# A change to a kernel

A Trainium2 kernel in raw Bass. Each change is traced through the code before it is run; then its result is given, and at the end why.

## The inputs

From the reference program:

~~~python
kernel_name = 'mk_hybrid_d1_jaxref_r8_11f4c0'
~~~

The reference program's inputs, by name, type and shape:

~~~text
L0_attn_a_x: float32 [1, 2048, 128]
L0_attn_a_qkv_w: float32 [384, 128]
L0_attn_a_qkv_b: float32 [384]
L0_attn_a_kn_g: float32 [8]
L0_attn_a_kn_b: float32 [8]
L0_attn_a_vn_g: float32 [8]
L0_attn_a_vn_b: float32 [8]
L0_attn_a_temperature: float32 [16, 1, 1]
L0_attn_a_attn_bias: float32 [16, 8, 8]
L0_attn_a_p1_w: float32 [128, 128]
L0_attn_a_p1_b: float32 [128]
L0_attn_a_p2_w: float32 [128, 128]
L0_attn_a_p2_b: float32 [128]
L0_attn_b_W_w: float32 [3072, 128]
L0_attn_b_W_b: float32 [3072]
L0_attn_b_out_w: float32 [128, 1024]
L0_attn_b_out_b: float32 [128]
L0_ffn_w_gate: int32 [384, 128]
L0_ffn_w_up: int32 [384, 128]
L0_ffn_w_down: int32 [128, 384]
~~~

## The kernel

This version passes the check below.

~~~python
import math
from contextlib import ExitStack
import concourse.bass as bass
from concourse import mybir
F32 = mybir.dt.float32
F32R = mybir.dt.float32r
F16 = mybir.dt.float16
I32 = mybir.dt.int32
ALU = mybir.AluOpType
ACT = mybir.ActivationFunctionType
AX = mybir.AxisListType.X
P = 128
EPS = 1e-5
BLK = 512
DH = 64
HD = 8
VW = 2 * DH + 1
LAG = 3
RING = 4
P_SCALE = math.log(32.0)
V_LIMIT = 2.0 ** 13
PAIR = 64
HEAD = 32
ROT = 6
MAX_FROM = 5
SIDE = 3
SHIFT_AT = 29
def aux_jobs(p, last):
    v, parity = p % HEAD, (p // HEAD + 1) % 2
    jobs = []
    for b in range(4):
        if p % PAIR == (HEAD + 8 * b + 12) % PAIR:
            jobs.append(("turn", b))
        if p % PAIR == (HEAD + 8 * b + 13) % PAIR:
            jobs.append(("out", b))
    if last and p >= HEAD:
        return jobs
    if v < 2:
        jobs += [("proj", parity, 2 * v), ("proj", parity, 2 * v + 1)]
    if MAX_FROM <= v < SHIFT_AT:
        n = sum(SIDE - len(aux_jobs(p - v + u + PAIR, True)) for u in range(MAX_FROM, v))
        jobs += [("max", parity, k) for k in range(n, min(64, n + SIDE - len(jobs)))]
    if v == SHIFT_AT:
        jobs.append(("shift", parity))
    return jobs
def max_operands(n):
    return (n // 2, n % 2) if n < 16 else (8 + (n - 16) // 2, n % 2) if n < 32 else ((n - 32) // 2, 2 + n % 2)
def low_on_dve(p, last):
    if last and HEAD <= p:
        return p % 3 == 1
    return p % HEAD in (3, 30)
def block_program(nc, a):
    T = a["xT"].shape[1]
    C = P
    NT, NB = T // P, T // BLK
    H2 = a["wkq"].shape[0]
    NP = H2 // 2
    FH = a["wd"].shape[0] // P
    assert T == 2048 and a["xT"].shape[0] == C and H2 * DH == 1024 and FH == 3
    with ExitStack() as ctx:
        def sb(name, shape, dt=F32):
            return ctx.enter_context(nc.sbuf_tensor(name, shape, dt))
        def sem(name):
            return ctx.enter_context(nc.semaphore(name))
        ps = ctx.enter_context(nc.psum_tensor("ps", [P, 8, BLK], F32))
        s_ps = ps[:, 0:4, :].rearrange("p (r k) n -> p r k n", r=2)
        o_ps = ps[:, 4:6, :]
        aux_ps = ps[:, 6:8, :]
        xT = sb("xT_sb", [P, T])
        xnT = sb("xnT", [P, T])
        consts = sb("consts", [P, 4, P])
        ident, centre, mean, first_row = (consts[:, i, :] for i in range(4))
        columns = sb("columns", [P, 5 + HD + 8])
        bq, p1b, p2b, out_b, temp = (columns[:, i:i + 1] for i in range(5))
        kv_bias8, v_bias = columns[:, 5:5 + HD], columns[:, 5 + HD:]
        eps = sb("eps", [P, 1])
        k1 = [sb(f"k1_{i}", [P, T], F32R) for i in range(2)]
        k2 = [sb(f"k2_{i}", [P, T], F32R) for i in range(2)]
        q1 = [sb(f"q1_{i}", [P, T], F32R) for i in range(2)]
        q2 = [sb(f"q2_{i}", [P, T], F32R) for i in range(2)]
        v_flat = sb("v_all", [P, H2 * NT * VW], F16)
        v_all = v_flat[:].rearrange("p (h t v) -> p h t v", h=H2, t=NT)
        v_head = [sb(f"v_head{i}", [P, NT, VW], F16) for i in range(2)]
        wkq = [sb(f"wkq{i}", [P, P]) for i in range(2)]
        bkq = [sb(f"bkq{i}", [P, 1]) for i in range(2)]
        wo = sb("wo_pair", [P, C])
        unscale = sb("unscale", [P, 1])
        p32 = sb("p32", [P, RING, 2 * BLK])
        p_hi = sb("p_hi", [P, RING, 2 * BLK], F16)
        p_lo = sb("p_lo", [P, RING, 2 * BLK], F16)
        maxes = sb("maxes", [P, NT, NB])
        row_max = sb("row_max", [P, NT])
        neg_max = sb("neg_max", [P, NT])
        shift = sb("shift", [NT, P], F32R)
        rden = sb("rden", [P, 2, 2])
        o_low = sb("o_low", [P, 2, 2, DH])
        o_sb = sb("o_sb", [P, NT, 2 * DH])
        oT = sb("oT", [P, BLK])
        v_unscale = sb("v_unscale", [P, NP])
        y_bias = sb("y_bias", [P, 1])
        v_norm = sb("v_norm", [P, NP])
        v_pow = sb("v_pow", [P, NP])
        v_scale = sb("v_scale", [P, NP])
        wgu = sb("wgu", [P, 2 * FH, P])
        wd = sb("wd", [P, FH, P])
        room = v_flat[:].bitcast(F32)
        at = [0]
        def carve(n):
            at[0] += n
            assert at[0] <= room.shape[1]
            return room[:, at[0] - n:at[0]]
        kv = carve(NT * 256).rearrange("p (t n) -> p t n", n=256)
        kv_sq = carve(2048).rearrange("p (r n) -> p r n", r=2)
        qT, attT, hT = carve(T), carve(T), carve(T)
        w_a = carve(5 * P)
        rows = carve(4 * HD + 256)
        gb8 = rows[:, 0:4 * HD].rearrange("p (s n) -> p s n", n=HD)
        wkv, wkv_b = w_a[:, 0:256], rows[:, 4 * HD:]
        wq, p1w, p2w = (w_a[:, 256 + i * P:256 + (i + 1) * P] for i in range(3))
        wkv_mean = carve(64)
        mask = carve(P)
        gamma, beta = carve(256), carve(256)
        kv_rstd = carve(4 * 128).rearrange("p (u n) -> p u n", u=4)
        kv_bd, kv_bias = carve(P), carve(P)
        ff_room = room[:, 0:6 * BLK + 2 * BLK]
        ff_h = ff_room[:, 0:6 * BLK].rearrange("p (r n) -> p r n", r=6)
        ff_s = ff_room[:, 6 * BLK:8 * BLK].rearrange("p (r n) -> p r n", r=2)
        wv = p_hi[:].rearrange("p r n -> p (r n)").bitcast(F32)[:, 0:1024].rearrange("p (j c) -> p j c", c=C)
        wv_sq = p_hi[:].rearrange("p r n -> p (r n)").bitcast(F32)[:, 1024:2048].rearrange("p (j c) -> p j c", c=C)
        ints = p_lo[:].rearrange("p r n -> p (r n)").bitcast(I32)[:, 0:3 * FH * P].rearrange("p (j c) -> p j c", c=P)
        wvT = o_sb[:].rearrange("p t n -> p (t n)")[:, 0:1024]
        woT = o_sb[:].rearrange("p t n -> p (t n)")[:, 1024:2048].rearrange("p (j c) -> p j c", c=C)
        ln_sq = p32[:, :, 0:BLK]
        ln_std = p32[:, 0, BLK:2 * BLK]
        v32 = p32[:].rearrange("p r n -> p (r n)").rearrange("p (s n) -> p s n", n=BLK)
        def f32(ap):
            return ap.bitcast(F32)
        x_in = [sem(f"x_in{b}") for b in range(NB)]
        const_in, a_in, ff_in, vw_in, bias_in = (
            sem(n) for n in ("const_in", "a_in", "ff_in", "vw_in", "bias_in"))
        dve_step = sem("dve_step")
        centred, squared, averaged, rooted, inverted, spread_std, normed = (
            sem(n) for n in ("centred", "squared", "averaged", "rooted", "inverted", "spread_std", "normed"))
        kv_done, kv_moved, kv_squared, kv_summed, kv_rooted, kv_scaled, kv_gamma, kv_ready = (
            sem(n) for n in ("kv_done", "kv_moved", "kv_squared", "kv_summed", "kv_rooted", "kv_scaled",
                             "kv_gamma", "kv_ready"))
        zeros_done = sem("zeros_done")
        gamma_ready, q_done, q_moved, kvprod_done, kv_bd_ready = (
            sem(n) for n in ("gamma_ready", "q_done", "q_moved", "kvprod_done", "kv_bd_ready"))
        att_done, att_moved, p1_done, gelu_done, p2_done, x_new = (
            sem(n) for n in ("att_done", "att_moved", "p1_done", "gelu_done", "p2_done", "x_new"))
        ff_ready, gu_done, silu_done, h_done, down_done = (
            sem(n) for n in ("ff_ready", "gu_done", "silu_done", "h_done", "down_done"))
        v_summed, v_rooted, wv_scaled, wv_turned, wv_ready, v_done, v_moved, v_lo_done, ones_done = (
            sem(n) for n in ("v_summed", "v_rooted", "wv_scaled", "wv_turned", "wv_ready", "v_done",
                             "v_moved", "v_lo_done", "ones_done"))
        w_in = [sem(f"w_in{i}") for i in range(2)]
        v_in = [sem(f"v_in{i}") for i in range(2)]
        wo_in = sem("wo_in")
        kq_split = sem("kq_split")
        spread_hi = sem("spread_hi")
        spread_lo = [sem(f"spread_lo{i}") for i in range(2)]
        shift_ready, shift_in = sem("shift_ready"), sem("shift_in")
        neg_max_ready = sem("neg_max_ready")
        aux_done, aux_used = sem("aux_done"), sem("aux_used")
        scores_done, exp_done, hi_done = sem("scores_done"), sem("exp_done"), sem("hi_done")
        lo_pool, lo_dve = sem("lo_pool"), sem("lo_dve")
        pv_done, o_read, o_used = sem("pv_done"), sem("o_read"), sem("o_used")
        stored = sem("stored")
        AUX_PAIR = sum(len(aux_jobs(p, False)) for p in range(ROT, ROT + PAIR))
        def first_jobs(p):
            return [j for j in aux_jobs(p, False) if j[0] in ("proj", "max", "shift")]
        PROLOGUE = [j for p in range(ROT) for j in first_jobs(p)]
        AUX_FIRST = NB + 4 * NT + 1
        assert AUX_PAIR % 2 == 0
        def aux_before(p, last, first=False):
            if first:
                return AUX_FIRST + sum(len(first_jobs(q)) for q in range(p))
            return AUX_FIRST + len(PROLOGUE) + sum(len(aux_jobs(q, last)) for q in range(ROT, p))
        def low_count(p, last, dve):
            return sum(low_on_dve(q % PAIR, last) == dve for q in range(p + 1))
        LOW_PAIR = {dve: low_count(PAIR - 1, False, dve) for dve in (True, False)}
        block = ctx.enter_context(nc.Block())
        @block.sync
        def _(sp):
            for b in range(NB):
                sp.dma_start(xT[:, b * BLK:(b + 1) * BLK], a["xT"][:, b * BLK:(b + 1) * BLK]).then_inc(x_in[b], 16)
            sp.dma_start(w_a, a["w_a"]).then_inc(a_in, 16)
            sp.dma_start(rows, a["rows"].rearrange("(o n) -> o n", o=1).broadcast_to([P, 4 * HD + 256])
                         ).then_inc(a_in, 16)
            sp.dma_start(mask, a["mask"]).then_inc(a_in, 16)
            def load_w(i, n):
                sp.dma_start(wkq[i][:], a["wkq"][bass.ds(n, 1), :, :].rearrange("o c m -> (o c) m")
                             ).then_inc(w_in[i], 16)
                sp.dma_start(bkq[i][:], a["bkq"][bass.ds(n, 1), :].rearrange("o (m u) -> (o m) u", u=1)
                             ).then_inc(w_in[i], 16)
            def load_v(i, n):
                sp.dma_start(v_head[i][:].rearrange("p t v -> p (t v)"),
                             v_all[:, bass.ds(n, 1), :, :].rearrange("p o t v -> p (o t v)")).then_inc(v_in[i], 16)
            def load_wo(g):
                sp.dma_start(wo[:], a["woT"][bass.ds(g * P, P), :]).then_inc(wo_in, 16)
                sp.dma_start(unscale[:], v_unscale[:, bass.ds(g, 1)]).then_inc(wo_in, 16)
            def spread(i, n, half):
                cols = slice(half * T // 2, (half + 1) * T // 2)
                sp.wait_ge(kq_split, n * 2 + half + 1)
                sp.dma_start(f32(q1[i][0:DH, cols]), f32(k1[i][DH:P, cols])).then_inc(spread_hi, 16)
                sp.dma_start(f32(q1[i][DH:P, cols]), f32(k1[i][DH:P, cols])).then_inc(spread_hi, 16)
                sp.dma_start(f32(k2[i][DH:P, cols]), f32(k1[i][0:DH, cols])).then_inc(spread_hi, 16)
                sp.wait_ge(spread_hi, n * 96 + half * 48 + 48)
                sp.dma_start(f32(k1[i][DH:P, cols]), f32(q2[i][0:DH, cols])).then_inc(spread_lo[half], 16)
            def place_shift(i, n):
                sp.wait_ge(shift_ready, n + 1)
                for half in range(2):
                    sp.wait_ge(spread_lo[half], n * 16 + 16)
                sp.dma_start(f32(q2[i][0:1, :]).rearrange("o (t n) -> o t n", t=NT), f32(shift[:])).then_inc(shift_in, 16)
            load_w(0, 0)
            load_w(1, 1)
            for half in range(2):
                spread(0, 0, half)
            sp.wait_ge(v_lo_done, 2 * NT)
            sp.wait_ge(ones_done, 3)
            load_v(0, 0)
            load_v(1, 1)
            load_wo(0)
            place_shift(0, 0)
            for half in range(2):
                spread(1, 1, half)
            def pair_moves(g, last):
                if not last:
                    load_w(0, g * 2 + 2)
                place_shift(1, g * 2 + 1)
                if last:
                    return
                for half in range(2):
                    spread(0, g * 2 + 2, half)
                load_w(1, g * 2 + 3)
                sp.wait_ge(pv_done, g * PAIR + HEAD)
                load_v(0, g * 2 + 2)
                place_shift(0, g * 2 + 2)
                for half in range(2):
                    spread(1, g * 2 + 3, half)
                sp.wait_ge(pv_done, g * PAIR + PAIR)
                load_v(1, g * 2 + 3)
                sp.wait_ge(aux_used, g * AUX_PAIR + aux_before(ROT + PAIR, False))
                load_wo(g + 1)
            with sp.Fori(0, NP - 1) as g:
                pair_moves(g, False)
            pair_moves(NP - 1, True)
            for b in range(NB):
                sp.wait_ge(x_new, 2 * NB + b + 1)
                sp.dma_start(a["out"][:, b * BLK:(b + 1) * BLK], xT[:, b * BLK:(b + 1) * BLK]).then_inc(stored, 16)
            sp.wait_ge(stored, 16 * NB)
        @block.tensor
        def _(pe):
            def cols(b):
                return slice(b * BLK, (b + 1) * BLK)
            def layernorm(k, x_ready):
                def average(b):
                    pe.wait_ge(squared, NB * k + b + 1)
                    pe.matmul(ps[32 * b:32 * b + 32, 7, :], mean[:, 0:32], ln_sq[:, b, :], start=True, stop=True
                              ).then_inc(averaged, 1)
                for b in range(NB):
                    pe.wait_ge(*x_ready(b))
                    pe.matmul(ps[:, b, :], centre, xT[:, cols(b)], start=True, stop=True).then_inc(centred, 1)
                    if b:
                        average(b - 1)
                average(NB - 1)
                pe.wait_ge(inverted, k + 1)
                for b in range(NB):
                    pe.matmul(ps[:, 4 + b, :], first_row[32 * b:32 * b + 32, :], ln_std[32 * b:32 * b + 32, :],
                              start=True, stop=True).then_inc(spread_std, 1)
            def swiglu(f, k):
                n = NB * FH
                def down(b):
                    pe.wait_ge(h_done, n * f + FH * (b + 1))
                    for j in range(FH):
                        last = pe.matmul(ps[:, b, :], wd[:, j, :], ff_h[:, (b % 2) * FH + j, :],
                                         start=(j == 0), stop=(j == FH - 1))
                    last.then_inc(down_done, 1)
                for i in range(n):
                    b, j = divmod(i, FH)
                    pe.wait_ge(normed, NB * k + (2 if i == 0 else NB))
                    if i >= 2:
                        pe.wait_ge(h_done, n * f + i - 1)
                    bank = 4 + 2 * (i % 2)
                    pe.matmul(ps[:, bank, :], wgu[:, j, :], xnT[:, cols(b)], start=True, stop=True)
                    pe.matmul(ps[:, bank + 1, :], wgu[:, FH + j, :], xnT[:, cols(b)], start=True, stop=True
                              ).then_inc(gu_done, 1)
                    if j == 1 and b:
                        down(b - 1)
                down(NB - 1)
            pe.wait_ge(const_in, 16)
            layernorm(0, lambda b: (x_in[b], 16))
            pe.wait_ge(gamma_ready, 1)
            for u in range(4):
                pe.wait_ge(normed, 2 if u == 0 else NB)
                for t in range(4 * u, 4 * u + 4):
                    last = pe.matmul(ps[:, t // 2, (t % 2) * 256:(t % 2) * 256 + 256], xnT[:, t * P:(t + 1) * P],
                                     wkv, start=True, stop=True, skip_group_check=True)
                last.then_inc(kv_done, 1)
            for b in range(NB):
                pe.wait_ge(kv_moved, b // 2 + 1)
                pe.matmul(ps[:, b, :], wq, xnT[:, cols(b)], start=True, stop=True).then_inc(q_done, 1)
            pe.wait_ge(kv_moved, 4)
            pe.wait_ge(wv_scaled, 1)
            for j in range(NP):
                pe.transpose(ps[:, 5 + j // 4, (j % 4) * P:(j % 4 + 1) * P], wv[:, j, :], ident)
            pe.wait_ge(bias_in, 32)
            for j in range(NP):
                last = pe.matmul(ps[:, 7, 0:1], woT[:, j, :], v_bias[:, j:j + 1], start=(j == 0), stop=(j == NP - 1))
            last.then_inc(wv_turned, 1)
            for t in range(NT):
                pe.wait_ge(kv_ready, t // 4 + 1)
                last = pe.matmul(ps[:, 4, 0:P], kv[:, t, 0:P], kv[:, t, P:2 * P], start=(t == 0), stop=(t == NT - 1))
            last.then_inc(kvprod_done, 1)
            pe.wait_ge(kv_bd_ready, 1)
            pe.wait_ge(wv_ready, 1)
            for s in range(NB + 2):
                if s < NB:
                    pe.wait_ge(q_moved, s + 1)
                    pe.matmul(ps[:, s, :], kv_bd, qT[:, cols(s)], start=True, stop=True).then_inc(att_done, 1)
                if 1 <= s <= NB:
                    pe.wait_ge(att_moved, s)
                    pe.matmul(ps[:, 3 + s, :], p1w, attT[:, cols(s - 1)], start=True, stop=True).then_inc(p1_done, 1)
                if s >= 2:
                    pe.wait_ge(gelu_done, s - 1)
                    pe.matmul(ps[:, s - 2, :], p2w, hT[:, cols(s - 2)], start=True, stop=True).then_inc(p2_done, 1)
            layernorm(1, lambda b: (x_new, b + 1))
            pe.wait_ge(ff_ready, 1)
            swiglu(0, 1)
            layernorm(2, lambda b: (x_new, NB + b + 1))
            def aux(job, bank):
                out = aux_ps[:, bank, :]
                kind, i = job[0], job[1]
                if kind == "proj":
                    return pe.matmul(out, wkq[i][:], xnT[:, cols(job[2])], start=True, stop=True)
                if kind == "max":
                    t, kb = max_operands(job[2])
                    return pe.matmul(out, q1[i][:, t * P:(t + 1) * P], k1[i][:, cols(kb)], start=True, stop=True)
                if kind == "shift":
                    return pe.transpose(out[0:NT, 0:P], neg_max[:], ident)
                if kind == "turn":
                    for t in range(4):
                        last = pe.transpose(out[:, t * P:(t + 1) * P], o_sb[:, 4 * i + t, :], ident)
                    return last
                return pe.matmul(out, wo[:], oT[:], start=True, stop=True)
            def scores(p, kt):
                i, (qb, kp) = p // HEAD % 2, divmod(p % HEAD, 8)
                k = slice((2 * kp + kt) * P, (2 * kp + kt + 1) * P)
                out = s_ps[:, p % 2, kt, :]
                pe.matmul(out, k1[i][:, k], q1[i][:, cols(qb)], start=True, stop=False)
                last = pe.matmul(out, k2[i][:, k], q2[i][:, cols(qb)], start=False, stop=True)
                if kt == 1:
                    last.then_inc(scores_done, 1)
            def times_v(p):
                i, v = p // HEAD % 2, p % HEAD
                for kt in range(2):
                    k = 2 * (v % 8) + kt
                    for t in range(4):
                        at0 = (t % 2) * VW
                        w = slice(kt * BLK + t * P, kt * BLK + (t + 1) * P)
                        pe.matmul(o_ps[:, t // 2, at0:at0 + VW], p_hi[:, p % RING, w], v_head[i][:, k, :],
                                  start=(k == 0 and t % 2 == 0), stop=False, skip_group_check=True)
                        last = pe.matmul(o_ps[:, t // 2, at0:at0 + DH + 1], p_lo[:, p % RING, w],
                                         v_head[i][:, k, 0:DH + 1], start=False, stop=(k == NT - 1),
                                         skip_group_check=True)
                last.then_inc(pv_done, 1)
            pe.wait_ge(normed, 3 * NB)
            pe.wait_ge(w_in[0], 32)
            for b in range(NB):
                if b >= 2:
                    pe.wait_ge(aux_used, b - 1)
                aux(("proj", 0, b), b % 2).then_inc(aux_done, 1)
            def first_max(n):
                if n == 0:
                    pe.wait_ge(spread_lo[0], 16)
                if n == 16:
                    pe.wait_ge(spread_lo[1], 16)
                pe.wait_ge(aux_used, NB + n - 1)
                aux(("max", 0, n), n % 2).then_inc(aux_done, 1)
            AHEAD = 10
            for i in range(2 * NT):
                t, half = divmod(i, 2)
                if i >= 4:
                    pe.wait_ge(v_moved, i - 3)
                pe.matmul(ps[:, i % 4, :], xnT[:, t * P:(t + 1) * P], wvT[:, half * BLK:(half + 1) * BLK],
                          start=True, stop=True).then_inc(v_done, 1)
                for n in range(3 * (i - AHEAD), min(3 * (i - AHEAD) + 3, 4 * NT)):
                    if n >= 0:
                        first_max(n)
            pe.wait_ge(neg_max_ready, 1)
            pe.wait_ge(aux_used, NB + 4 * NT - 1)
            aux(("shift", 0), (NB + 4 * NT) % 2).then_inc(aux_done, 1)
            def tick(g, p, last, first=False):
                c = g * PAIR + p
                n = g * 2 + p // HEAD
                jobs = first_jobs(p) if first else aux_jobs(p, last)
                done = aux_before(p, last, first)
                def side(k):
                    if k >= len(jobs):
                        return
                    job, m = jobs[k], done + k if first else g * AUX_PAIR + done + k
                    if job[0] == "proj" and job[2] == 0:
                        pe.wait_ge(w_in[job[1]], (g + (p // HEAD + 1) // 2) * 32 + 32)
                    for half in range(2):
                        if job[0] == "max" and job[2] == 16 * half:
                            pe.wait_ge(spread_lo[half], (n + 1) * 16 + 16)
                    if job[0] == "shift":
                        pe.wait_ge(neg_max_ready, n + 2)
                    if job[0] == "turn":
                        pe.wait_ge(o_used, g * 8 + 5 + job[1])
                    if job[0] == "out" and job[1] == 0:
                        pe.wait_ge(wo_in, g * 32 + 32)
                    pe.wait_ge(aux_used, m if job[0] == "out" else m - 1)
                    aux(job, (done + k) % 2).then_inc(aux_done, 1)
                side(0)
                if not (last and p >= PAIR):
                    if p % HEAD == 0:
                        pe.wait_ge(shift_in, n * 16 + 16)
                    if first and p < 2:
                        pe.wait_ge(v_moved, 2 * NT)
                    else:
                        pe.wait_ge(hi_done, c - 1)
                    scores(p, 0)
                    side(1)
                    scores(p, 1)
                else:
                    side(1)
                side(2)
                q = p - LAG
                with_v = not (first and q < 0) and not (last and q >= PAIR)
                if with_v:
                    if q % HEAD == 0:
                        pe.wait_ge(v_in[q // HEAD % 2], (g + q // PAIR) * 16 + 16)
                    if q % 8 == 0 and not (first and q == 0):
                        pe.wait_ge(o_read, g * 8 + q // 8)
                    owner = low_on_dve(q % PAIR, last)
                    pe.wait_ge(lo_dve if owner else lo_pool, g * LOW_PAIR[owner] + low_count(q, last, owner))
                    times_v(q)
                assert len(jobs) <= 3
            for p in range(ROT):
                tick(0, p, False, first=True)
            with pe.Fori(0, NP - 1) as g:
                for p in range(ROT, ROT + PAIR):
                    tick(g, p, False)
            for p in range(ROT, ROT + PAIR):
                tick(NP - 1, p, True)
            layernorm(3, lambda b: (aux_used, (NP - 1) * AUX_PAIR + aux_before(ROT + PAIR, True)))
            swiglu(1, 3)
        @block.scalar
        def _(act):
            act.dma_start(consts[:], a["consts"]).then_inc(const_in, 16)
            act.dma_start(wv, a["wv"].rearrange("(j p) c -> p j c", p=P)).then_inc(vw_in, 16)
            act.dma_start(columns[:], a["columns"]).then_inc(bias_in, 16)
            act.dma_start(ints[:, 0:2 * FH, :], a["wgu"]).then_inc(ff_in, 16)
            act.dma_start(ints[:, 2 * FH:3 * FH, :], a["wd"].rearrange("(j p) d -> p j d", p=P)).then_inc(ff_in, 16)
            act.dma_start(woT, a["woT"].rearrange("(j p) d -> p j d", p=P)).then_inc(bias_in, 16)
            def cols(b):
                return slice(b * BLK, (b + 1) * BLK)
            def layernorm(k):
                for b in range(NB):
                    act.wait_ge(centred, NB * k + b + 1)
                    nc.scalar.activation(ln_sq[:, b, :], ps[:, b, :], ACT.Square).then_inc(squared, 1)
                act.wait_ge(averaged, NB * k + NB)
                if k == 0:
                    act.wait_ge(ff_ready, 1)
                nc.scalar.activation(ln_std, ps[:, 7, :], ACT.Sqrt, bias=eps[:]).then_inc(rooted, 1)
            def swiglu(f):
                n = NB * FH
                for i in range(n):
                    act.wait_ge(gu_done, n * f + i + 1)
                    if i >= 2:
                        act.wait_ge(h_done, n * f + i - 1)
                    nc.scalar.activation(ff_s[:, i % 2, :], ps[:, 4 + 2 * (i % 2), :], ACT.Silu).then_inc(silu_done, 1)
            act.wait_ge(v_summed, 1)
            nc.scalar.activation(v_norm[:], v_norm[:], ACT.Sqrt, scale=float(C)).then_inc(v_rooted, 1)
            layernorm(0)
            for u in range(4):
                act.wait_ge(kv_moved, u + 1)
                if u >= 2:
                    act.wait_ge(kv_summed, u - 1)
                nc.scalar.activation(kv_sq[:, u % 2, :], kv[:, 4 * u:4 * u + 4, :].rearrange("p t n -> p (t n)"),
                                     ACT.Square).then_inc(kv_squared, 1)
                act.wait_ge(q_done, u + 1)
                nc.scalar.activation(qT[:, cols(u)], ps[:, u, :], ACT.Identity, bias=bq).then_inc(q_moved, 1)
                act.wait_ge(kv_summed, u + 1)
                nc.scalar.activation(kv_rstd[:, u, :], kv_rstd[:, u, :], ACT.Sqrt, bias=eps[:], scale=1.0 / HD
                                     ).then_inc(kv_rooted, 1)
            for b in range(NB):
                act.wait_ge(p1_done, b + 1)
                nc.scalar.activation(hT[:, cols(b)], ps[:, 4 + b, :], ACT.Gelu, bias=p1b).then_inc(gelu_done, 1)
            layernorm(1)
            swiglu(0)
            layernorm(2)
            act.wait_ge(normed, 3 * NB)
            for i in range(2 * NT):
                t, half = divmod(i, 2)
                act.wait_ge(v_done, i + 1)
                nc.scalar.activation(v_all[:, half * 8:half * 8 + 8, t, 0:DH],
                                     ps[:, i % 4, :].rearrange("p (h d) -> p h d", d=DH), ACT.Copy)
                if i >= 8:
                    act.wait_ge(v_lo_done, i - 7)
                nc.scalar.activation(v32[:, i % 8, :], ps[:, i % 4, :], ACT.Copy).then_inc(v_moved, 1)
            def tick(g, p, last, first=False):
                c = g * PAIR + p
                src = s_ps[:, p % 2, :, :].rearrange("p k n -> p (k n)")
                act.wait_ge(scores_done, c + 1)
                if not (first and p < RING):
                    q = p - RING
                    owner = low_on_dve(q % PAIR, last)
                    act.wait_ge(lo_dve if owner else lo_pool, g * LOW_PAIR[owner] + low_count(q, last, owner))
                nc.scalar.activation(p32[:, p % RING, :], src, ACT.Exp, scale=DH ** -0.5).then_inc(exp_done, 1)
                if not (first and p < RING):
                    act.wait_ge(pv_done, c - RING + 1)
                nc.scalar.activation(p_hi[:, p % RING, :], src, ACT.Exp, scale=DH ** -0.5).then_inc(hi_done, 1)
            act.wait_ge(v_lo_done, 2 * NT)
            for p in range(ROT):
                tick(0, p, False, first=True)
            with act.Fori(0, NP - 1) as g:
                for p in range(ROT, ROT + PAIR):
                    tick(g, p, False)
            for p in range(ROT, PAIR):
                tick(NP - 1, p, True)
            layernorm(3)
            swiglu(1)
        @block.vector
        def _(dve):
            steps = {"n": 0, "g": None, "per": 0}
            def step_wait(k):
                steps["n"] += k
                dve.wait_ge(dve_step, steps["n"] if steps["g"] is None else steps["g"] * steps["per"] + steps["n"])
            def link(ins):
                ins.then_inc(dve_step, 1)
                step_wait(1)
            def cols(b):
                return slice(b * BLK, (b + 1) * BLK)
            def layernorm(k):
                for b in range(NB):
                    dve.wait_ge(squared, NB * k + b + 1)
                    nc.vector.tensor_copy(xnT[:, cols(b)], ps[:, b, :]).then_inc(dve_step, 1)
                dve.wait_ge(rooted, k + 1)
                nc.vector.reciprocal(ln_std, ln_std).then_inc(inverted, 1)
                step_wait(NB)
                for b in range(NB):
                    dve.wait_ge(spread_std, NB * k + b + 1)
                    nc.vector.tensor_tensor(xnT[:, cols(b)], ps[:, 4 + b, :], xnT[:, cols(b)], ALU.mult
                                            ).then_inc(normed, 1)
            def swiglu(f):
                n = NB * FH
                def down(b):
                    dve.wait_ge(down_done, NB * f + b + 1)
                    nc.vector.tensor_tensor(xT[:, cols(b)], ps[:, b, :], xT[:, cols(b)], ALU.add
                                            ).then_inc(x_new, 1)
                for i in range(n):
                    b, j = divmod(i, FH)
                    dve.wait_ge(silu_done, n * f + i + 1)
                    if b >= 2 and j == 0:
                        dve.wait_ge(down_done, NB * f + b - 1)
                    nc.vector.tensor_tensor(ff_h[:, (b % 2) * FH + j, :], ps[:, 5 + 2 * (i % 2), :], ff_s[:, i % 2, :],
                                            ALU.mult).then_inc(h_done, 1)
                    if j == 2 and b:
                        down(b - 1)
                down(NB - 1)
            nc.vector.memset(eps[:], EPS)
            dve.wait_ge(vw_in, 16)
            link(nc.vector.tensor_tensor(wv_sq, wv, wv, ALU.mult))
            nc.vector.tensor_reduce(v_norm[:], wv_sq, AX, ALU.add).then_inc(v_summed, 1)
            dve.wait_ge(ff_in, 32)
            nc.vector.tensor_scalar(wgu[:], ints[:, 0:2 * FH, :], 1.0 / 127.0, None, ALU.mult)
            nc.vector.tensor_scalar(wd[:], ints[:, 2 * FH:3 * FH, :], 1.0 / 127.0, None, ALU.mult
                                    ).then_inc(ff_ready, 1)
            dve.wait_ge(v_rooted, 1)
            link(nc.vector.tensor_scalar(v_norm[:], v_norm[:], 1e-30, None, ALU.max))
            link(nc.vector.tensor_scalar(v_pow[:].bitcast(I32), v_norm[:].bitcast(I32), 0x7F800000, None,
                                         ALU.bitwise_and))
            nc.vector.tensor_scalar(v_unscale[:], v_pow[:], 1.0 / V_LIMIT, None, ALU.mult)
            link(nc.vector.reciprocal(v_scale[:], v_pow[:]))
            link(nc.vector.tensor_scalar(v_scale[:], v_scale[:], V_LIMIT, None, ALU.mult))
            nc.vector.tensor_tensor(wv, wv, v_scale[:].unsqueeze(2).broadcast_to([P, NP, C]), ALU.mult
                                    ).then_inc(wv_scaled, 1)
            dve.wait_ge(a_in, 48)
            for w in (wkv, wkv_b):
                w8 = w.rearrange("p (h d) -> p h d", d=HD)
                link(nc.vector.tensor_reduce(wkv_mean[:, 0:32], w8, AX, ALU.add))
                link(nc.vector.scalar_tensor_tensor(w8, wkv_mean[:, 0:32].unsqueeze(2).broadcast_to([P, 32, HD]),
                                                    -1.0 / HD, w8, ALU.mult, ALU.add))
            for s in range(2):
                for dst, i in ((gamma, s), (beta, 2 + s)):
                    last = nc.vector.tensor_copy(dst[:, s * C:(s + 1) * C].rearrange("p (h d) -> p h d", d=HD),
                                                 gb8[:, i, :].unsqueeze(1).broadcast_to([P, C // HD, HD]))
            last.then_inc(gamma_ready, 1)
            dve.wait_ge(bias_in, 32)
            nc.vector.tensor_tensor(kv_bias.rearrange("p (h e) -> p h e", e=HD),
                                    mask.rearrange("p (h e) -> p h e", e=HD),
                                    kv_bias8.unsqueeze(1).broadcast_to([P, C // HD, HD]), ALU.mult)
            link(nc.vector.tensor_scalar(temp, temp, 1.0 / T, None, ALU.mult))
            layernorm(0)
            def kv_move(u):
                dve.wait_ge(kv_done, u + 1)
                nc.vector.tensor_tensor(kv[:, 4 * u:4 * u + 4, :],
                                        ps[:, 2 * u:2 * u + 2, :].rearrange("p b (t n) -> p (b t) n", n=256),
                                        wkv_b.unsqueeze(1).broadcast_to([P, 4, 256]), ALU.add
                                        ).then_inc(kv_moved, 1)
            def groups(u):
                return kv[:, 4 * u:4 * u + 4, :].rearrange("p t (h d) -> p (t h) d", d=HD)
            def kv_sum(u):
                dve.wait_ge(kv_squared, u + 1)
                nc.vector.tensor_reduce(kv_rstd[:, u, :], kv_sq[:, u % 2, :].rearrange("p (g d) -> p g d", d=HD),
                                        AX, ALU.add).then_inc(kv_summed, 1)
            def kv_norm(u):
                dve.wait_ge(kv_rooted, u + 1)
                link(nc.vector.reciprocal(kv_rstd[:, u, :], kv_rstd[:, u, :]))
                nc.vector.tensor_tensor(groups(u), groups(u),
                                        kv_rstd[:, u, :].unsqueeze(2).broadcast_to([P, 128, HD]), ALU.mult
                                        ).then_inc(kv_scaled, 1)
            kv_move(0)
            kv_move(1)
            kv_sum(0)
            kv_norm(0)
            kv_move(2)
            kv_move(3)
            for u in range(1, 4):
                kv_sum(u)
                kv_norm(u)
            dve.wait_ge(wv_turned, 1)
            nc.vector.tensor_copy(wvT.rearrange("p (b n) -> p b n", b=2), ps[:, 5:7, :])
            nc.vector.tensor_scalar(y_bias[:], ps[:, 7, 0:1], out_b[:], None, ALU.add).then_inc(wv_ready, 1)
            dve.wait_ge(kvprod_done, 1)
            link(nc.vector.scalar_tensor_tensor(kv_bd, ps[:, 4, 0:P], temp, mask, ALU.mult, ALU.mult))
            nc.vector.tensor_tensor(kv_bd, kv_bd, kv_bias, ALU.add).then_inc(kv_bd_ready, 1)
            def att_move(b):
                dve.wait_ge(att_done, b + 1)
                nc.vector.tensor_tensor(attT[:, cols(b)], ps[:, b, :], xnT[:, cols(b)], ALU.add).then_inc(att_moved, 1)
            def a_out(b):
                link(nc.vector.tensor_tensor(xT[:, cols(b)], xT[:, cols(b)], xnT[:, cols(b)], ALU.add))
                dve.wait_ge(p2_done, b + 1)
                nc.vector.scalar_tensor_tensor(xT[:, cols(b)], ps[:, b, :], p2b, xT[:, cols(b)], ALU.add, ALU.add
                                               ).then_inc(x_new, 1)
            for b in range(NB):
                att_move(b)
            for b in range(NB):
                a_out(b)
            layernorm(1)
            swiglu(0)
            layernorm(2)
            link(nc.vector.tensor_scalar(xT[:], xT[:], y_bias[:], None, ALU.add))
            def take(job, bank, m, n):
                dve.wait_ge(aux_done, m + 1)
                src = aux_ps[:, bank, :]
                kind, i = job[0], job[1]
                if kind == "proj":
                    b = job[2]
                    link(nc.vector.tensor_scalar(k1[i][:, cols(b)], src, bkq[i][:], None, ALU.add))
                    if b % 2:
                        nc.vector.scalar_tensor_tensor(q2[i][:, cols(b)], src, bkq[i][:], f32(k1[i][:, cols(b)]),
                                                       ALU.add, ALU.subtract).then_inc(aux_used, 1)
                        dve.wait_ge(aux_used, m + 1)
                        dve.sem_inc(kq_split)
                    else:
                        nc.vector.scalar_tensor_tensor(q2[i][:, cols(b)], src, bkq[i][:], f32(k1[i][:, cols(b)]),
                                                       ALU.add, ALU.subtract).then_inc(aux_used, 1)
                elif kind == "max":
                    t, kb = max_operands(job[2])
                    ins = nc.vector.tensor_reduce(maxes[:, t, kb:kb + 1], src, AX, ALU.max).then_inc(aux_used, 1)
                    if job[2] == 4 * NT - 1:
                        dve.wait_ge(aux_used, m + 1)
                        link(nc.vector.tensor_reduce(row_max[:], maxes[:], AX, ALU.max))
                        nc.vector.tensor_scalar(neg_max[:], row_max[:], -1.0, P_SCALE * DH ** 0.5, ALU.mult, ALU.add
                                                ).then_inc(neg_max_ready, 1)
                elif kind == "shift":
                    if not (isinstance(n, int) and n < 0):
                        dve.wait_ge(shift_in, n * 16 + 16)
                    nc.vector.tensor_copy(shift[:], src[0:NT, 0:P]).then_inc(aux_used, 1)
                    dve.wait_ge(aux_used, m + 1)
                    dve.sem_inc(shift_ready)
                elif kind == "turn":
                    nc.vector.tensor_scalar(oT[:], src, unscale[:], None, ALU.mult).then_inc(aux_used, 1)
                else:
                    nc.vector.tensor_tensor(xT[:, cols(job[1])], src, xT[:, cols(job[1])], ALU.add
                                            ).then_inc(aux_used, 1)
            dve.wait_ge(w_in[0], 32)
            for b in range(NB):
                take(("proj", 0, b), b % 2, b, -1)
            for n in range(4 * NT):
                take(("max", 0, n), n % 2, NB + n, -1)
            take(("shift", 0), (NB + 4 * NT) % 2, NB + 4 * NT, -1)
            def low(g, p, last):
                c = g * PAIR + p
                dve.wait_ge(hi_done, c + 1)
                if not (isinstance(c, int) and c < RING):
                    dve.wait_ge(pv_done, c - RING + 1)
                nc.vector.tensor_tensor(p_lo[:, p % RING, :], p32[:, p % RING, :], p_hi[:, p % RING, :], ALU.subtract
                                        ).then_inc(lo_dve, 1)
            def o_move(g, q):
                o4 = o_ps[:, :, 0:2 * VW].rearrange("p b (t v) -> p b t v", v=VW)
                qb, i = q // 8 % 4, q // HEAD % 2
                dst = o_sb[:, 4 * qb:4 * qb + 4, i * DH:(i + 1) * DH].rearrange("p (b t) d -> p b t d", b=2)
                dve.wait_ge(pv_done, g * PAIR + q + 1)
                nc.vector.tensor_copy(o_low[:], o4[:, :, :, DH + 1:VW]).then_inc(dve_step, 1)
                nc.vector.reciprocal(rden[:].unsqueeze(3), o4[:, :, :, DH:DH + 1]).then_inc(dve_step, 1)
                step_wait(1)
                nc.vector.tensor_tensor(o_low[:], o4[:, :, :, 0:DH], o_low[:], ALU.add).then_inc(o_read, 1)
                dve.wait_ge(o_read, g * 8 + q // 8 + 1)
                step_wait(1)
                nc.vector.tensor_tensor(dst, o_low[:], rden[:].unsqueeze(3).broadcast_to([P, 2, 2, DH]), ALU.mult
                                        ).then_inc(o_used, 1)
            def tick(g, p, last, first=False):
                jobs = first_jobs(p) if first else aux_jobs(p, last)
                done = aux_before(p, last, first)
                for k, job in enumerate(jobs):
                    m = done + k if first else g * AUX_PAIR + done + k
                    take(job, (done + k) % 2, m, g * 2 + p // HEAD)
                if p and low_on_dve((p - 1) % PAIR, last) and not (last and p - 1 >= PAIR):
                    low(g, p - 1, last)
                q = p - LAG
                if q >= 0 and q % 8 == 7 and not (last and q >= PAIR):
                    o_move(g, q)
            for p in range(ROT):
                tick(0, p, False, first=True)
            steps["per"] = 8 + 2 * 8 + 2
            with dve.Fori(0, NP - 1) as g:
                steps["g"], before = g, steps["n"]
                for p in range(ROT, ROT + PAIR):
                    tick(g, p, False)
                assert steps["n"] - before == steps["per"], steps["n"] - before
            steps["g"], steps["n"] = None, before + (NP - 1) * steps["per"]
            for p in range(ROT, ROT + PAIR):
                tick(NP - 1, p, True)
            layernorm(3)
            swiglu(1)
        @block.gpsimd
        def _(pool):
            for i in range(2):
                nc.gpsimd.memset(k2[i][0:DH, :].bitcast(F32), 0.0).then_inc(zeros_done, 1)
            for i in range(2):
                pool.wait_ge(zeros_done, i + 1)
                nc.gpsimd.memset(k2[i][0:1, :].bitcast(F32), 1.0).then_inc(ones_done, 1)
            for u in range(4):
                kv_u = kv[:, 4 * u:4 * u + 4, :]
                pool.wait_ge(kv_scaled, u + 1)
                nc.gpsimd.tensor_tensor(kv_u, kv_u, gamma.unsqueeze(1).broadcast_to([P, 4, 256]), ALU.mult
                                        ).then_inc(kv_gamma, 1)
                pool.wait_ge(kv_gamma, u + 1)
                nc.gpsimd.tensor_tensor(kv_u, kv_u, beta.unsqueeze(1).broadcast_to([P, 4, 256]), ALU.add
                                        ).then_inc(kv_ready, 1)
            pool.wait_ge(x_new, 2 * NB)
            nc.gpsimd.memset(v_all[:, :, :, DH:DH + 1], 1.0).then_inc(ones_done, 1)
            for i in range(2 * NT):
                t, half = divmod(i, 2)
                heads = slice(half * 8, half * 8 + 8)
                pool.wait_ge(v_moved, i + 1)
                nc.gpsimd.tensor_tensor(v_all[:, heads, t, DH + 1:VW],
                                        v32[:, i % 8, :].rearrange("p (h d) -> p h d", d=DH),
                                        v_all[:, heads, t, 0:DH], ALU.subtract).then_inc(v_lo_done, 1)
            def tick(g, p, last, first=False):
                if low_on_dve(p % PAIR, last):
                    return
                c = g * PAIR + p
                pool.wait_ge(hi_done, c + 1)
                if not (first and p < RING):
                    pool.wait_ge(pv_done, c - RING + 1)
                nc.gpsimd.tensor_tensor(p_lo[:, p % RING, :], p32[:, p % RING, :], p_hi[:, p % RING, :], ALU.subtract
                                        ).then_inc(lo_pool, 1)
            for p in range(ROT):
                tick(0, p, False, first=True)
            with pool.Fori(0, NP - 1) as g:
                for p in range(ROT, ROT + PAIR):
                    tick(g, p, False)
            for p in range(ROT, PAIR):
                tick(NP - 1, p, True)
def kernel(**inputs):
    import numpy as np
    import concourse.bacc as bacc
    from concourse.bass_utils import run_bass_kernel_spmd as run
    x = {k.replace("L0_", ""): np.asarray(v) for k, v in inputs.items()}
    C, T, H2, H = 128, x["attn_a_x"].shape[1], 16, 16
    W, bW = x["attn_b_W_w"], x["attn_b_W_b"]
    D = H2 * DH
    by_head = lambda w: w.reshape(H2, DH, *w.shape[1:])
    eye = np.eye(C, dtype=np.float32)
    first_row = np.zeros((C, C), np.float32)
    first_row[::32] = 1.0
    arrays = {
        "xT": x["attn_a_x"][0].T,
        "w_a": np.concatenate([x["attn_a_qkv_w"][C:], x["attn_a_qkv_w"][:C], x["attn_a_p1_w"], x["attn_a_p2_w"]]).T,
        "rows": np.concatenate([x["attn_a_kn_g"], x["attn_a_vn_g"], x["attn_a_kn_b"], x["attn_a_vn_b"],
                                x["attn_a_qkv_b"][C:]]),
        "columns": np.concatenate([
            np.stack([x["attn_a_qkv_b"][:C], x["attn_a_p1_b"], x["attn_a_p2_b"], x["attn_b_out_b"],
                      np.repeat(x["attn_a_temperature"].reshape(-1), C // H)], axis=1),
            x["attn_a_attn_bias"].reshape(C, C // H), bW[2 * D:].reshape(D // C, C).T], axis=1),
        "wkq": np.concatenate([by_head(W[D:2 * D]), by_head(W[0:D])], axis=1).transpose(0, 2, 1),
        "bkq": np.concatenate([by_head(bW[D:2 * D]), by_head(bW[0:D])], axis=1),
        "wv": W[2 * D:], "woT": x["attn_b_out_w"].T,
        "wgu": np.concatenate([x["ffn_w_gate"], x["ffn_w_up"]]).reshape(-1, C, C).transpose(2, 0, 1),
        "wd": x["ffn_w_down"].T,
        "consts": np.stack([eye, eye - np.float32(1.0 / C), np.full((C, C), 1.0 / C, np.float32), first_row], axis=1),
        "mask": np.kron(np.eye(H, dtype=np.float32), np.ones((C // H, C // H), np.float32)),
    }
    nc = bacc.Bacc("TRN2", target_bir_lowering=False, num_devices=1)
    maps, args = {}, {}
    for name, v in arrays.items():
        v = np.ascontiguousarray(v)
        maps[f"in_{name}"] = v
        args[name] = nc.dram_tensor(f"in_{name}", v.shape, mybir.dt.from_np(v.dtype), kind="ExternalInput").ap()
    args["out"] = nc.dram_tensor("out_xT", (C, T), F32, kind="ExternalOutput").ap()
    block_program(nc, args)
    r = run(nc, [maps], core_ids=[0])
    return np.ascontiguousarray(np.asarray(r.results[0]["out_xT"]).T).reshape(1, T, C)
~~~

## The check

Each version is built for the chip and then run in the instruction-level simulator with its race detector on. The run must end, and the outputs must be finite and agree with the reference within bounds. A version can fail by a data race, a semaphore race, a deadlock, NaN or inf, wrong values, a read of memory that it has not written, or a refusal by the build. The simulator fills memory that was never written with NaN and refuses most reads of bytes that still belong to an earlier tile.

## Change 1, to the kernel above

~~~diff
--- before.py
+++ after.py
@@ -93,7 +93,7 @@
         neg_max = sb("neg_max", [P, NT])
         shift = sb("shift", [NT, P], F32R)
         rden = sb("rden", [P, 2, 2])
-        o_low = sb("o_low", [P, 2, 2, DH])
+        o_raw = sb("o_raw", [P, 2, 2, VW])
         o_sb = sb("o_sb", [P, NT, 2 * DH])
         oT = sb("oT", [P, BLK])
         v_unscale = sb("v_unscale", [P, NP])
@@ -408,7 +408,7 @@
                     if job[0] == "shift":
                         pe.wait_ge(neg_max_ready, n + 2)
                     if job[0] == "turn":
-                        pe.wait_ge(o_used, g * 8 + 5 + job[1])
+                        pe.wait_ge(o_used, g * 8 + 6 + job[1])
                     if job[0] == "out" and job[1] == 0:
                         pe.wait_ge(wo_in, g * 32 + 32)
                     pe.wait_ge(aux_used, m if job[0] == "out" else m - 1)
@@ -503,23 +503,31 @@
                 nc.scalar.activation(v32[:, i % 8, :], ps[:, i % 4, :], ACT.Copy).then_inc(v_moved, 1)
             def tick(g, p, last, first=False):
                 c = g * PAIR + p
-                src = s_ps[:, p % 2, :, :].rearrange("p k n -> p (k n)")
-                act.wait_ge(scores_done, c + 1)
-                if not (first and p < RING):
-                    q = p - RING
-                    owner = low_on_dve(q % PAIR, last)
-                    act.wait_ge(lo_dve if owner else lo_pool, g * LOW_PAIR[owner] + low_count(q, last, owner))
-                nc.scalar.activation(p32[:, p % RING, :], src, ACT.Exp, scale=DH ** -0.5).then_inc(exp_done, 1)
-                if not (first and p < RING):
-                    act.wait_ge(pv_done, c - RING + 1)
-                nc.scalar.activation(p_hi[:, p % RING, :], src, ACT.Exp, scale=DH ** -0.5).then_inc(hi_done, 1)
+                q = p - LAG
+                if not (last and p >= PAIR):
+                    src = s_ps[:, p % 2, :, :].rearrange("p k n -> p (k n)")
+                    act.wait_ge(scores_done, c + 1)
+                    if not (first and p < RING):
+                        r = p - RING
+                        owner = low_on_dve(r % PAIR, last)
+                        act.wait_ge(lo_dve if owner else lo_pool, g * LOW_PAIR[owner] + low_count(r, last, owner))
+                    nc.scalar.activation(p32[:, p % RING, :], src, ACT.Exp, scale=DH ** -0.5).then_inc(exp_done, 1)
+                if q >= 0 and q % 8 == 7 and not (last and q >= PAIR):
+                    act.wait_ge(pv_done, g * PAIR + q + 1)
+                    act.wait_ge(o_used, g * 8 + q // 8 + 1)
+                    nc.scalar.activation(o_raw[:], o_ps[:, :, 0:2 * VW].rearrange("p b (t v) -> p b t v", v=VW),
+                                         ACT.Copy).then_inc(o_read, 1)
+                if not (last and p >= PAIR):
+                    if not (first and p < RING):
+                        act.wait_ge(pv_done, c - RING + 1)
+                    nc.scalar.activation(p_hi[:, p % RING, :], src, ACT.Exp, scale=DH ** -0.5).then_inc(hi_done, 1)
             act.wait_ge(v_lo_done, 2 * NT)
             for p in range(ROT):
                 tick(0, p, False, first=True)
             with act.Fori(0, NP - 1) as g:
                 for p in range(ROT, ROT + PAIR):
                     tick(g, p, False)
-            for p in range(ROT, PAIR):
+            for p in range(ROT, ROT + PAIR):
                 tick(NP - 1, p, True)
             layernorm(3)
             swiglu(1)
@@ -691,30 +699,34 @@
                     dve.wait_ge(pv_done, c - RING + 1)
                 nc.vector.tensor_tensor(p_lo[:, p % RING, :], p32[:, p % RING, :], p_hi[:, p % RING, :], ALU.subtract
                                         ).then_inc(lo_dve, 1)
-            def o_move(g, q):
-                o4 = o_ps[:, :, 0:2 * VW].rearrange("p b (t v) -> p b t v", v=VW)
+            dve.sem_inc(o_used)
+            def o_sum(g, q):
+                dve.wait_ge(o_read, g * 8 + q // 8 + 1)
+                nc.vector.reciprocal(rden[:].unsqueeze(3), o_raw[:, :, :, DH:DH + 1]).then_inc(dve_step, 1)
+                nc.vector.tensor_tensor(o_raw[:, :, :, 0:DH], o_raw[:, :, :, 0:DH], o_raw[:, :, :, DH + 1:VW], ALU.add
+                                        ).then_inc(dve_step, 1)
+                steps["n"] += 2
+            def o_divide(q):
                 qb, i = q // 8 % 4, q // HEAD % 2
                 dst = o_sb[:, 4 * qb:4 * qb + 4, i * DH:(i + 1) * DH].rearrange("p (b t) d -> p b t d", b=2)
-                dve.wait_ge(pv_done, g * PAIR + q + 1)
-                nc.vector.tensor_copy(o_low[:], o4[:, :, :, DH + 1:VW]).then_inc(dve_step, 1)
-                nc.vector.reciprocal(rden[:].unsqueeze(3), o4[:, :, :, DH:DH + 1]).then_inc(dve_step, 1)
-                step_wait(1)
-                nc.vector.tensor_tensor(o_low[:], o4[:, :, :, 0:DH], o_low[:], ALU.add).then_inc(o_read, 1)
-                dve.wait_ge(o_read, g * 8 + q // 8 + 1)
-                step_wait(1)
-                nc.vector.tensor_tensor(dst, o_low[:], rden[:].unsqueeze(3).broadcast_to([P, 2, 2, DH]), ALU.mult
-                                        ).then_inc(o_used, 1)
+                step_wait(0)
+                nc.vector.tensor_tensor(dst, o_raw[:, :, :, 0:DH], rden[:].unsqueeze(3).broadcast_to([P, 2, 2, DH]),
+                                        ALU.mult).then_inc(o_used, 1)
             def tick(g, p, last, first=False):
                 jobs = first_jobs(p) if first else aux_jobs(p, last)
                 done = aux_before(p, last, first)
-                for k, job in enumerate(jobs):
-                    m = done + k if first else g * AUX_PAIR + done + k
-                    take(job, (done + k) % 2, m, g * 2 + p // HEAD)
+                q = p - LAG - 1
+                ends = q >= 0 and q % 8 == 7 and not (last and q >= PAIR)
+                for k in range(3):
+                    if k < len(jobs):
+                        m = done + k if first else g * AUX_PAIR + done + k
+                        take(jobs[k], (done + k) % 2, m, g * 2 + p // HEAD)
+                    if k == 0 and ends:
+                        o_sum(g, q)
+                    if k == 1 and ends:
+                        o_divide(q)
                 if p and low_on_dve((p - 1) % PAIR, last) and not (last and p - 1 >= PAIR):
                     low(g, p - 1, last)
-                q = p - LAG
-                if q >= 0 and q % 8 == 7 and not (last and q >= PAIR):
-                    o_move(g, q)
             for p in range(ROT):
                 tick(0, p, False, first=True)
             steps["per"] = 8 + 2 * 8 + 2
~~~

### Trace

1. Hunks in order.
 - `o_low` [P,2,2,64] becomes `o_raw` [P,2,2,129] fp32.
 - PE `turn` waits `o_used` at `g*8+6+job[1]`, formerly 5.
 - ACT tick: the old body is guarded by `not (last and p >= PAIR)`. A Copy of `o_ps` (banks 4, 5) into `o_raw` sits between the two Exps. It waits on `pv_done` and `o_used` and increments `o_read`.
 - The last ACT loop runs to `ROT + PAIR`.
 - DVE: `dve.sem_inc(o_used)` once; `o_move` becomes `o_sum` and `o_divide`, run at q = p-4 between aux jobs.

2. Space, per partition.
 - xT, xnT 16384; consts 2048; columns and eps 88; k1, k2, q1, q2 65536; v_flat 66048; v_head 8256.
 - wkq, bkq, wo, unscale 1548; p32 16384; p_hi and p_lo 16384; maxes, row_max, neg_max, shift, rden 912.
 - o_raw 2064; o_sb 8192; oT 2048; v_unscale, y_bias, v_norm, v_pow, v_scale 132; wgu and wd 4608.
 - The sum is 210632 bytes. The Trainium skill's SBUF page gives about 208 KiB usable, so about 2,200 remain. Rounding each small tensor up to 32 bytes would cost roughly 200. It fits.

3. Is the new ACT operand legal? `o_ps[:, :, 0:2*VW]` has steps 512, 129, 1 over 2, 2, 129 elements of fp32 PSUM. ACT may read PSUM, and the Exp already reads two banks in one instruction. The output is SBUF with the same shape.
 Are all 258 columns per bank written? For t%2 = 0 and 1, `p_hi` matmuls write columns 0:129 and 129:258, so every column read has a writer.

4. Does `o_used` count correctly with the offset? `sem_inc` makes it 1.
 - ACT at q=7 waits `0*8+0+1` = 1, met by the `sem_inc`.
 - At q=15 it waits 2, met by the first divide. At q=63 it waits 8, met by seven divides plus one. In pair g the first wait is 8g+1, meaning all 8g earlier divides.
 - Turn b needs the divide of q = 32+8b+7, whose index is 4+b; after it the value is 8g+6+b, which is the new constant.
 The `sem_inc` precedes the first divide in the DVE stream by several ticks. The divide is issued only after waits on `o_read`, and that chain itself starts from the `sem_inc`. Increments therefore arrive in one order.

5. `o_read` by hand. ACT copies at p = q+3 = 10, 18, ..., 66, eight per pair, giving 1..8. PE at p=11 (q=8) waits `o_read` 1, and at p=67 (q=64) waits 8g+8. The first `times_v` writing banks 4 and 5 after the copy is that q, so no PE write meets the ACT read in those banks. The copy waits `pv_done >= g*64+q+1`, attached to the last matmul of `times_v(q)`; matmuls complete in program order, so earlier ones have landed. DVE reads only banks 6 and 7 during this time.

6. Does ACT's new wait form a cycle? At tick 10 ACT has finished p32 for 10, which needed `scores_done` 11 and lo of 6. It then needs `pv_done` 8.
 - PE tick 10 needs `hi_done` 9 before `scores(10)`, given by ACT tick 8. `times_v(7)` needs lo of 7, which needs `hi_done` 8 and `pv_done` 4.
 - PE's side jobs in tick 10 wait `aux_used` up to m-1. DVE ticks up to 10 need no later ACT result; the latest, `low(9)` if it were on DVE, needs `hi_done` 10, from ACT tick 9.
 PE tick 11 needs `hi_done` 10 for `scores(11)`, then `o_read` 1. ACT tick 10 gives it without needing PE tick 11.
 Middle trip, q=39: ACT tick 42 waits `o_used` 8g+5, from the divide at DVE tick 35. DVE tick 35 is seven ticks earlier. No cycle.

7. In the last pair, DVE owns lo for p%3 == 1 from p=32. Could `o_sum` at DVE tick q+4 block an lo that ACT needs before the copy? `times_v(q)` needs lo(q), issued by DVE tick q+1 at the latest. ACT's p32 at tick q+3 needs lo(q-1). Both precede DVE tick q+4. lo(q+3) comes after `o_sum`, but `hi_done` for q+3 itself comes after the copy, so nothing earlier awaits it.

8. Final ticks: at p=64, 65 ACT emits nothing, since q is 61, 62. At p=66 it has q=63, waits `pv_done` for 64 of the pair, then copies. `src` is not used under the false guard. DVE divides at p=67, PE turns b=3 at p=68 waiting 8g+9, and the `out` follows at 69. `layernorm(3)` on PE waits for that `aux_used`; the chain passes through `o_used`, `o_read` and `pv_done`, so banks 4 and 5, p32 and the lo reads are finished.

9. DVE step counts. `o_sum` adds 2 to n; both instructions increment `dve_step`. A proj `link` between sum and divide waits for n+1 including those two, matching the in-order stream. `step_wait(0)` requires every prior increment. With fewer than two jobs, `range(3)` still runs k=0 and k=1. Per pair: 8 proj links, 8 sums times 2, 2 max links, equal to 26 in `steps["per"]`.

10. Hazards on `o_raw` and `rden`. The Vector page warns that same-engine read-after-write needs a semaphore.
 - The divide reads the add's output and `rden` after `step_wait(0)`: closed.
 - Reciprocal reads element 64 of each 129; the add writes 0:64 and reads 65:129, all disjoint from element 64, and its output is exactly its first input.
 - Next overwrite by ACT waits `o_used`, which follows divide, add and reciprocal. The next reciprocal overwriting `rden` waits `o_read`, which follows that ACT wait.

11. Among what is removed with `o_move` are its DVE `pv_done` wait and direct PSUM reads. `low` has its own `pv_done` wait, and `o_sum` inherits `pv_done` through `o_read`. First write to `o_sb` (aliasing `wvT` and `woT`) still follows all v matmuls. Overwriting `o_sb` for block 3 at q=31 of the next pair comes long after DVE took turn 3 under `aux_done`.

12. No fault was found. The riskiest new access is ACT's overwrite of `o_raw` while DVE may still divide; `act.wait_ge(o_used, g * 8 + q // 8 + 1)` with the initial `dve.sem_inc(o_used)` closes it, and the turn offset of 6 matches. The remaining doubt is how the detector treats a semaphore raised by both a bare increment and an engine instruction. The forecast is a pass.

Verdict before the run: it passes the check (chance of passing: 88 in 100).

### Result

The version passed the check.

## Why change 1 passed

A near version failed with a data race:

~~~text
RaceCondition: Single-core race (core 0)
READ(row_max) without proper synchronization with prior op WRITE(row_max) which is DVE instruction #347, but this READ is only synchronized with DVE instructions through #346.
Prior Instruction I-6998 : DVE TensorReduce wait:S[aux_used]>=R[DVE_tmp_6993] out=[dt.float32@row_max_set:[[16, 128], [1, 16]]] in=[dt.float32@maxes_set:[[64, 128], [4, 16], [1, 4]]] op=AluOpType.max axis=AxisListType.X  update:S[dve_step]++1
[cut]
~~~

From that version to this one:

~~~diff
--- before.py
+++ after.py
@@ -409,5 +409,5 @@
                         pe.wait_ge(neg_max_ready, n + 2)
                     if job[0] == "turn":
-                        pe.wait_ge(o_used, g * 8 + 5 + job[1])
+                        pe.wait_ge(o_used, g * 8 + 6 + job[1])
                     if job[0] == "out" and job[1] == 0:
                         pe.wait_ge(wo_in, g * 32 + 32)
@@ -515,6 +515,5 @@
                 if q >= 0 and q % 8 == 7 and not (last and q >= PAIR):
                     act.wait_ge(pv_done, g * PAIR + q + 1)
-                    if not (isinstance(g, int) and g == 0 and q < 8):
-                        act.wait_ge(o_used, g * 8 + q // 8)
+                    act.wait_ge(o_used, g * 8 + q // 8 + 1)
                     nc.scalar.activation(o_raw[:], o_ps[:, :, 0:2 * VW].rearrange("p b (t v) -> p b t v", v=VW),
                                          ACT.Copy).then_inc(o_read, 1)
@@ -701,4 +700,5 @@
                 nc.vector.tensor_tensor(p_lo[:, p % RING, :], p32[:, p % RING, :], p_hi[:, p % RING, :], ALU.subtract
                                         ).then_inc(lo_dve, 1)
+            dve.sem_inc(o_used)
             def o_sum(g, q):
                 dve.wait_ge(o_read, g * 8 + q // 8 + 1)
@@ -706,8 +706,9 @@
                 nc.vector.tensor_tensor(o_raw[:, :, :, 0:DH], o_raw[:, :, :, 0:DH], o_raw[:, :, :, DH + 1:VW], ALU.add
                                         ).then_inc(dve_step, 1)
+                steps["n"] += 2
             def o_divide(q):
                 qb, i = q // 8 % 4, q // HEAD % 2
                 dst = o_sb[:, 4 * qb:4 * qb + 4, i * DH:(i + 1) * DH].rearrange("p (b t) d -> p b t d", b=2)
-                step_wait(2)
+                step_wait(0)
                 nc.vector.tensor_tensor(dst, o_raw[:, :, :, 0:DH], rden[:].unsqueeze(3).broadcast_to([P, 2, 2, DH]),
                                         ALU.mult).then_inc(o_used, 1)
~~~

The fragile place is the DVE step count between `o_sum` and `o_divide`, because `take` can run in between and its `link` waits on the same `dve_step`. At p=59 (v=27, q=55) the jobs are max 62 and max 63. `o_sum` runs after k=0, then k=1 takes max 63, whose `link` issues the `row_max` reduce, and only then comes `o_divide`.

With n steps counted before `o_sum`, that reduce is the (n+3)th increment. In this version `steps["n"] += 2` stands in `o_sum`, so `link` waits for n+3, and `step_wait(0)` later adds nothing.

The near version counted the two only in `step_wait(2)`, after the take. Its `link` waited for n+1, which the reciprocal's increment already meets. The `neg_max` instruction then read `row_max` without waiting for the reduce. The message names that pair: `WRITE(row_max)` by DVE #347, with the read synchronised only through #346.

The rule is in the message and in the Vector engine skill page: the DRAIN does not make a same-engine read-after-write safe. In the starting kernel `o_move` counted its own steps before any other `link`. The `o_used` offset is equivalent in both versions: plus 1 in the waits, matched by one `sem_inc`.

On a chip. No chip run of this version is shown, and a pass in the simulator leaves that open.

The trace in hindsight. The forecast was right. Step 9 decided it: it saw that `o_sum` adds 2 at once, so a later `link` includes those two, and its total 8+16+2=26 recounts correctly.

Step 9 is false in "A proj `link` between sum and divide": proj jobs fall only at v 0 and 1, while `ends` ticks have v 3, 11, 19 or 27. The only link there is that of max 63 at p=59, which the trace did not locate.

Step 12 ranked the `o_raw` overwrite as riskiest; the near run shows the step count was the place that broke. Its doubt about a bare increment on `o_used` is settled for the simulator by the pass.

To carry over. When a change splits a counted sequence so that other instructions of the same engine run between its parts, check that the running count includes each increment at the point of issue, before any interleaved wait on that semaphore.
